# A change to a kernel

A Trainium2 kernel in raw Bass. Each change is traced through the code before it is run; then its result is given, and at the end why.

## The inputs

From the reference program:

~~~python
kernel_name = 'mk_adaln_attn_ffn_d1_seqx_r8_8a01f5'
~~~

The reference program's inputs, by name, type and shape:

~~~text
x: float32 [64, 32, 512]
itok_B_0_15: int32 [64]
itok_B_0_7: int32 [64]
L0_cond_weights: float32 [16, 32, 32]
L0_attn_Wq: float32 [512, 512]
L0_attn_Wk: float32 [128, 512]
L0_attn_Wv: float32 [128, 512]
L0_attn_Wo: float32 [512, 512]
L0_cond2_W: float32 [512, 512]
L0_cond2_Wr: float32 [8, 512]
L0_cond2_A: float32 [8, 16, 512]
L0_cond2_B: float32 [8, 512, 16]
L0_ffn_W: float32 [512, 512]
L0_ffn_bias: float32 [512]
L0_ffn_A: float32 [16, 16, 512]
L0_ffn_Bf: float32 [16, 512, 16]
L0_ffn_coeffs: float32 [16]
L0_ffn_scales: float32 [16]
~~~

## The kernel

This version passes the check below. Parts that the changes do not touch are left out, as marked.

~~~python
from contextlib import ExitStack
import concourse.bass as bass
from concourse import mybir
import numpy as np
P = 128
NSEQ, S, D = 64, 32, 512
SEQ_PER_TILE = P // S
TILES = NSEQ // SEQ_PER_TILE
PAIRS = TILES // 2
SLOTS = 2 * SEQ_PER_TILE
HKV, REP, HD = 8, 4, 16
C = D // P
QKV = D + 2 * HKV * HD
E2, R2 = 8, 16
EF = 16
ROUT = E2 * R2 + E2
FW = ROUT + D
HALF = FW // 2
OUT_A = HALF - ROUT
LANG_BIAS = 5.0
SCALING = 2.0
MASKED = -1.0e30
GATE_STEPS = 11
# ... lines 24 to 27 left out
ALU = mybir.AluOpType
ACT = mybir.ActivationFunctionType
AX = mybir.AxisListType
K_COS, K_SIN, K_MASK, K_IOTA, K_ID = 0, HD, 2 * HD, 2 * HD + S, 2 * HD + S + E2
K_ALL = K_ID + P
LOOP_FROM, LOOP_TO = 2, PAIRS - 2
def program(nc, x, xT, cond, lang, wcond, wqkv, wo, w2, a2r, b2, wf, af, bf, coeffs, scales, bias, consts, out):
# ... lines 35 to 38 left out
    with ctx:
        def sb(name, shape, dt=F32):
            return ctx.enter_context(nc.sbuf_tensor(name, shape, dt))
        def pb(name, shape):
            return ctx.enter_context(nc.psum_tensor(name, shape, F32))
        def sem(name):
            return ctx.enter_context(nc.semaphore(name))
        def pair_of(name, shape):
            return sb(name + "_hi", shape, F32R), sb(name + "_lo", shape, F32R)
# ... lines 48 to 54 left out
        wqkv_raw = sb("wqkv_raw", [P, C, QKV])
        wqkv_hi, wqkv_lo = pair_of("wqkv", [P, C, QKV])
        wo_raw = sb("wo_raw", [P, C, D])
        wo_hi, wo_lo = pair_of("wo", [P, C, D])
        w2_sb = sb("w2_sb", [P, C, D])
        wf_sb = sb("wf_sb", [P, C, D])
        wfull = sb("wfull", [P, C, D])
        a2r_sb = sb("a2r_sb", [P, C, ROUT])
        b2_sb = sb("b2_sb", [P, C, E2 * R2])
        af_sb = sb("af_sb", [P, 2, D])
        bf_sb = sb("bf_sb", [P, 2, D])
        cw = sb("cw", [P, 3, 2])
        bias_sb = sb("bias_sb", [P, D])
# ... lines 68 to 78 left out
        QT = sb("QT", [P, 2, SEQ_PER_TILE, REP, S])
        Kbd = sb("Kbd", [P, 2, HKV, P])
        Vbd = sb("Vbd", [P, 2, SEQ_PER_TILE, 2, 64])
        v_dram = nc.dram_tensor("v_scratch", [2, P, P], F32).ap()
# ... lines 83 to 92 left out
        lbias = sb("lbias", [P, E2])
        logits = sb("logits", [P, E2])
# ... lines 95 to 105 left out
        b_qkv = pb("b_qkv", [P, 1024])
        b_out0 = pb("b_out0", [P, 512])
        b_out1 = pb("b_out1", [P, 512])
        b_s = pb("b_s", [P, 512])
        b_pt = pb("b_pt", [P, 512])
        b_o = pb("b_o", [P, 512])
        b_out = [b_out0, b_out1]
        names = """const_in cond_in wqkv_in wo_in prep_in bias_in zeroed wqkv_h wqkv_l wo_h wo_l
            scaled wprod wfull_sb fused_sb fused_h fused_l a2r_h a2r_l
            mixed hT_h hT_l q_done kv_done rope_terms roped v_out qT kT qT_sb kT_sb
            scored masked maxed shifted expd summed inverted normed pT pT_sb pv oT_h oT_l
            wo_done x1_sum x1_h x1_l fin gate_steps gate_exp gated ghT ghT_h ghT_l fin2 y_sb
            xres_in ids_in sp_passed"""
        sm = {n: sem(n) for n in names.split()}
        x_in = [sem(f"x_in{t}") for t in range(2)]
        w_in = [sem(f"w_in{t}") for t in range(2)]
        v_scr = [sem(f"v_scr{t}") for t in range(2)]
        v_in = [sem(f"v_in{t}") for t in range(2)]
        k_in = [sem(f"k_in{t}") for t in range(2)]
        stored = [sem(f"stored{t}") for t in range(2)]
        def steps(engine, body):
            for i in range(-2, LOOP_FROM):
                body(i, i)
            with engine.Fori(LOOP_FROM, LOOP_TO) as i:
                body(i, LOOP_FROM)
            for i in range(LOOP_TO, PAIRS + 2):
                body(i, i)
        def pair(k):
            return 0 <= k < PAIRS
        block = ctx.enter_context(nc.Block())
        @block.sync
        def _(sp):
            sp.dma_start(cond_sb[0:1, :], cond.rearrange("(a n) -> a n", a=1)).then_inc(sm["cond_in"], 16)
            sp.dma_start(const[:, :], consts).then_inc(sm["const_in"], 16)
            sp.wait_ge(sm["cond_in"], 16)
            sp.wait_ge(sm["zeroed"], 3)
            def settled():
                sp.wait_ge(sm["cond_in"], 16)
            def load_x(n, t):
                settled()
                sp.dma_start(xt[:, t, :], x_t[2 * n + t]).then_inc(x_in[t], 16)
                for b in range(SEQ_PER_TILE):
                    at = 8 * n + 4 * t + b
                    which = sp.value_load(cond_sb[0:1, bass.ds(at, 1)], min_val=0, max_val=15)
                    sp.dma_start(wbd[S * b:S * b + S, t, S * b:S * b + S],
                                 wcond[bass.ds(which, 1)].rearrange("a c d -> (a c) d")).then_inc(w_in[t], 16)
            def spread_v(t):
                src = v_dram[t].rearrange("(k b) (h g d) -> k (b h) g d", b=SEQ_PER_TILE, h=2, g=4)
                for g in range(4):
                    dst = Vbd[S * g:S * g + S, t, :, :, HD * g:HD * g + HD]
                    sp.dma_start(dst.rearrange("p b h d -> p (b h) d"), src[:, :, g, :]).then_inc(v_in[t], 16)
            def passed():
                sp.sem_inc(sm["sp_passed"], 1)
            def v_to_dram(n, k, t):
                sp.wait_ge(sm["v_out"], 2 * n + t + 1)
                if k > 0:
                    passed()
                    sp.wait_ge(v_in[t], 64 * n)
                sp.dma_start(v_dram[t].rearrange("(k b) c -> b k c", b=SEQ_PER_TILE),
                             vst[:, t, :]).then_inc(v_scr[t], 16)
            def spread_k(n, k, t):
                sp.wait_ge(sm["kT_sb"], 2 * n + t + 1)
                for g in range(HKV):
                    r = slice(HD * g, HD * g + HD)
                    sp.dma_start(Kbd[r, t, g, :], kst[r, t, :]).then_inc(k_in[t], 16)
            def body(i, k):
# ... lines 172 to 180 left out
                if pair(k):
                    sp.wait_ge(v_scr[1], 16 * (i + 1))
                    if k > 0:
                        passed()
                        sp.wait_ge(sm["pv"], 8 * i)
                    spread_v(1)
                if pair(k - 2):
                    sp.wait_ge(sm["y_sb"], 2 * (2 * (i - 2) + 2))
                    settled()
# ... lines 190 to 203 left out
                if pair(k + 1):
                    sp.wait_ge(v_scr[0], 16 * (i + 2))
                    if k >= 0:
                        passed()
                        sp.wait_ge(sm["pv"], 8 * i + 4)
                    spread_v(0)
                    v_to_dram(i + 1, k + 1, 1)
                if pair(k - 1):
                    sp.wait_ge(sm["y_sb"], 2 * (2 * (i - 1) + 1))
# ... lines 213 to 221 left out
        def _(pool):
# ... lines 223 to 225 left out
            def subtract(dst, full, high, signal):
                nc.gpsimd.tensor_tensor(dst, full, high.bitcast(F32), ALU.subtract).then_inc(signal, 1)
            def shift(i, s):
                pool.wait_ge(sm["maxed"], 8 * i + s + 1)
                m = rowmax[:, s % 2, :].unsqueeze(2).broadcast_to([P, HKV, S])
                nc.gpsimd.tensor_tensor(att[:, s % 4], att[:, s % 4], m, ALU.subtract).then_inc(sm["shifted"], 1)
            def normalise(i, s):
                pool.wait_ge(sm["inverted"], 8 * i + s + 1)
                r = rowinv[:, s % 2, :].unsqueeze(2).broadcast_to([P, HKV, S])
                nc.gpsimd.tensor_tensor(att[:, s % 4], att[:, s % 4], r, ALU.mult).then_inc(sm["normed"], 1)
            def rope_sum(n, t):
                pool.wait_ge(sm["rope_terms"], 3 * (2 * n + t) + 3)
                nc.gpsimd.tensor_tensor(qk[:, :, :], rope_cos[:, :, :], rope_sin[:, :, :],
                                        ALU.add).then_inc(sm["roped"], 1)
            def x1_low(p, h):
                pool.wait_ge(sm["x1_h"], 2 * p + h + 1)
                subtract(x1_lo[:, 2 * h:2 * h + 2, :], x1[:, 2 * h:2 * h + 2, :],
                         x1_hi[:, 2 * h:2 * h + 2, :], sm["x1_l"])
            def fused_low(m):
                pool.wait_ge(sm["fused_h"], m + 1)
                if m < C:
                    subtract(fw_lo[:, m, ROUT:FW], fused[:, m % 2, :], fw_hi[:, m, ROUT:FW], sm["fused_l"])
                else:
                    subtract(bc_lo[:, :], fused[:, m % 2, :], bc_hi[:, :], sm["fused_l"])
            def body(i, k):
                for s in range(SLOTS):
                    if pair(k):
                        shift(i, s)
                    if s == 2 and pair(k + 1):
                        rope_sum(i + 1, 0)
                    if s == 7 and pair(k + 1):
                        rope_sum(i + 1, 1)
                    if s == 3 and pair(k - 1):
                        x1_low(i - 1, 0)
                    if pair(k):
                        normalise(i, s)
                    if s == 3 and pair(k - 1):
                        x1_low(i - 1, 1)
                    if k == 0 and s == 0:
                        pool.wait_ge(sm["wo_h"], 1)
                        subtract(wo_lo[:, :, :], wo_raw[:, :, :], wo_hi[:, :, :], sm["wo_l"])
                        pool.wait_ge(sm["a2r_h"], 1)
                        subtract(fw_lo[:, :, 0:ROUT], a2r_sb[:, :, :], fw_hi[:, :, 0:ROUT], sm["a2r_l"])
                    if k == 0 and 4 <= s:
# ... lines 270 to 272 left out
            steps(pool, body)
        @block.scalar
        def _(act):
            act.dma_start(wqkv_raw[:, 0:2, :], wqkv[:, 0:2, :]).then_inc(sm["wqkv_in"], 16)
            act.dma_start(wqkv_raw[:, 2:4, :], wqkv[:, 2:4, :]).then_inc(sm["wqkv_in"], 16)
            act.dma_start(wo_raw[:, :, :], wo).then_inc(sm["wo_in"], 16)
            for dst, src in ((af_sb[:, :, :], af), (bf_sb[:, :, :], bf), (wf_sb[:, :, :], wf),
                             (w2_sb[:, :, :], w2), (b2_sb[:, :, :], b2), (a2r_sb[:, :, :], a2r),
                             (cw[:, 0, :], coeffs), (cw[:, 1, :], scales)):
                act.dma_start(dst, src).then_inc(sm["prep_in"], 16)
            act.dma_start(bias_sb[:, :], bias.rearrange("(a n) -> a n", a=1).broadcast_to([P, D])
                          ).then_inc(sm["bias_in"], 16)
            act.wait_ge(sm["wqkv_in"], 32)
            for c in range(C):
                nc.scalar.copy(wqkv_hi[:, c, :], wqkv_raw[:, c, :]).then_inc(sm["wqkv_h"], 1)
            def mix_high(n, t):
                act.wait_ge(sm["mixed"], 2 * n + t + 1)
                nc.scalar.copy(hT_hi[:, t].rearrange("p c n -> p (c n)"), b_mix[:, :]).then_inc(sm["hT_h"], 1)
            def value_copy(n, k, t):
                act.wait_ge(sm["kv_done"], 2 * n + t + 1)
                if k > 0:
                    act.wait_ge(v_scr[t], 16 * n)
                nc.scalar.copy(vst[:, t, :], b_qkv[:, D + P:D + 2 * P]).then_inc(sm["v_out"], 1)
            def qk_copy(n, k, t):
                act.wait_ge(sm["qT"], 2 * n + t + 1)
                src = b_qkv[:, 0:D].rearrange("p (r b s) -> p b r s", r=REP, b=SEQ_PER_TILE)
                nc.scalar.copy(QT[:, t], src).then_inc(sm["qT_sb"], 1)
                act.wait_ge(sm["kT"], 2 * n + t + 1)
                if k > 0:
                    act.wait_ge(k_in[t], 128 * n)
                nc.scalar.copy(kst[:, t, :], b_qkv[:, D:D + P]).then_inc(sm["kT_sb"], 1)
# ... lines 304 to 325 left out
            def fused_high(m):
                act.wait_ge(sm["fused_sb"], 2 * m + 2 if m < C else 2 * C + 1)
                dst = fw_hi[:, m, ROUT:FW] if m < C else bc_hi[:, :]
                nc.scalar.copy(dst, fused[:, m % 2, :]).then_inc(sm["fused_h"], 1)
            def body(i, k):
                for s in range(SLOTS):
# ... lines 332 to 364 left out
                        mix_high(i + 2, 0)
                    if s == 7 and pair(k + 1):
                        qk_copy(i + 1, k + 1, 1)
                    if s == 0 and k == 0:
                        act.wait_ge(sm["wo_in"], 16)
                        nc.scalar.copy(wo_hi[:, :, :], wo_raw[:, :, :]).then_inc(sm["wo_h"], 1)
                        act.wait_ge(sm["prep_in"], 16 * 8)
                        nc.scalar.copy(fw_hi[:, :, 0:ROUT], a2r_sb[:, :, :]).then_inc(sm["a2r_h"], 1)
                    if k == 0 and 4 <= s:
                        fused_high(s - 4)
# ... lines 375 to 378 left out
        def _(dve):
            def low(dst, full, high, signal):
                nc.vector.tensor_tensor(dst, full, high.bitcast(F32), ALU.subtract).then_inc(signal, 1)
            def mix_low(n, t):
                dve.wait_ge(sm["hT_h"], 2 * n + t + 1)
                low(hT_lo[:, t].rearrange("p c n -> p (c n)"), b_mix[:, :],
                    hT_hi[:, t].rearrange("p c n -> p (c n)"), sm["hT_l"])
            def rope_products(n, k, t):
                dve.wait_ge(sm["q_done"], 2 * n + t + 1)
                dve.wait_ge(sm["v_out"], 2 * n + t + 1)
                if k > 0 or t > 0:
                    dve.wait_ge(sm["roped"], 2 * n + t)
                heads = (D + P) // HD
                q = b_qkv[:, 0:D + P].rearrange("p (h d) -> p h d", d=HD)
                c_out = rope_cos[:, :, :].rearrange("p c (h d) -> p (c h) d", d=HD)
                s_out = rope_sin[:, :, :].rearrange("p c (h d) -> p (c h) d", d=HD)
                half = HD // 2
                nc.vector.tensor_tensor(c_out, q, cos.unsqueeze(1).broadcast_to([P, heads, HD]),
                                        ALU.mult).then_inc(sm["rope_terms"], 1)
                for lo, hi in ((0, half), (half, 0)):
                    nc.vector.tensor_tensor(s_out[:, :, lo:lo + half], q[:, :, hi:hi + half],
                                            sin[:, lo:lo + half].unsqueeze(1).broadcast_to([P, heads, half]),
                                            ALU.mult).then_inc(sm["rope_terms"], 1)
            def mask_and_max(i, k, s):
                dve.wait_ge(sm["scored"], 8 * i + s + 1)
                m = mask.unsqueeze(1).broadcast_to([P, HKV, S])
                nc.vector.tensor_tensor(att[:, s % 4], b_s[:, 0:HKV * S].rearrange("p (g k) -> p g k", g=HKV), m,
                                        ALU.add).then_inc(sm["masked"], 1)
                dve.wait_ge(sm["masked"], 8 * i + s + 1)
                nc.vector.tensor_reduce(rowmax[:, s % 2, :], att[:, s % 4], AX.X, ALU.max).then_inc(sm["maxed"], 1)
            def row_sums(i, s):
                dve.wait_ge(sm["expd"], 8 * i + s + 1)
                nc.vector.tensor_reduce(rowsum[:, s % 2, :], att[:, s % 4], AX.X, ALU.add).then_inc(sm["summed"], 1)
                dve.wait_ge(sm["summed"], 8 * i + s + 1)
                nc.vector.reciprocal(rowinv[:, s % 2, :], rowsum[:, s % 2, :]).then_inc(sm["inverted"], 1)
            def o_low(i, t):
                dve.wait_ge(sm["oT_h"], 2 * i + t + 1)
                src = b_o[:, :].rearrange("p (b r s) -> p r b s", b=SEQ_PER_TILE, r=REP)
                low(oT_lo[:, :, t], src, oT_hi[:, :, t], sm["oT_l"])
            def add_residual(p, h):
                dve.wait_ge(sm["wo_done"], 2 * p + h + 1)
                dve.wait_ge(sm["xres_in"], 16 * (p + 1))
                nc.vector.tensor_tensor(x1[:, 2 * h:2 * h + 2, :], b_out[h][:, :].rearrange("p (c n) -> p c n", c=2),
                                        xres[:, 2 * h:2 * h + 2, :], ALU.add).then_inc(sm["x1_sum"], 1)
            def gating(p, t):
                done = [GATE_STEPS * (2 * p + t)]
                def count(instruction):
                    done[0] = done[0] + 1
                    instruction.then_inc(sm["gate_steps"], 1)
                def step(instruction):
                    count(instruction)
                    dve.wait_ge(sm["gate_steps"], done[0])
                dve.wait_ge(sm["ids_in"], 16 * (p + 1))
                step(nc.vector.tensor_scalar(lbias[:, :], iota, ids[:, t:t + 1], LANG_BIAS, ALU.is_equal, ALU.mult))
                dve.wait_ge(sm["fin"], 2 * p + t + 1)
                step(nc.vector.tensor_tensor(logits[:, :], b_out0[:, E2 * R2:ROUT], lbias[:, :], ALU.add))
                nc.vector.tensor_copy(gs[:, 6:7], logits[:, 0:1])
                step(nc.vector.max(top8[:, :], logits[:, :]))
                count(nc.vector.tensor_tensor(gs[:, 0:1], top8[:, 1:2], top8[:, 0:1], ALU.subtract))
                step(nc.vector.max_index(idx8[:, :], top8[:, :], logits[:, :]))
                step(nc.vector.tensor_copy(idxf[:, :], idx8[:, 0:2]))
                count(nc.vector.tensor_scalar(first[:, :], iota, idxf[:, 0:1], None, ALU.is_equal))
                dve.wait_ge(sm["gate_exp"], 2 * p + t + 1)
                count(nc.vector.tensor_scalar(gs[:, 2:3], gs[:, 1:2], 1.0 / SCALING, 1.0 / SCALING, ALU.mult, ALU.add))
                step(nc.vector.tensor_scalar(second[:, :], iota, idxf[:, 1:2], gs[:, 1:2], ALU.is_equal, ALU.mult))
                count(nc.vector.reciprocal(gs[:, 3:4], gs[:, 2:3]))
                step(nc.vector.tensor_tensor(gates[:, :], first[:, :], second[:, :], ALU.add))
                nc.vector.scalar_tensor_tensor(out=gh[:, :].rearrange("p (e r) -> p e r", e=E2),
                                               in0=b_out0[:, 0:E2 * R2].rearrange("p (e r) -> p e r", e=E2),
                                               scalar=gs[:, 3:4], in1=gates[:, :].unsqueeze(2).broadcast_to([P, E2, R2]),
                                               op0=ALU.mult, op1=ALU.mult).then_inc(sm["gated"], 1)
            def gh_low(p, t):
                dve.wait_ge(sm["ghT_h"], 2 * p + t + 1)
                low(ghT_lo[:, :], b_mix[:, 0:P], ghT_hi[:, :], sm["ghT_l"])
            def finish(p, k, t):
                dve.wait_ge(sm["fin2"], 2 * p + t + 1)
                if k > 0:
                    dve.wait_ge(stored[t], 16 * p)
                nc.vector.tensor_tensor(y[:, t, 0:OUT_A], b_out0[:, ROUT:HALF], bias_sb[:, 0:OUT_A],
                                        ALU.add).then_inc(sm["y_sb"], 1)
                nc.vector.tensor_tensor(y[:, t, OUT_A:D], b_out1[:, 0:HALF], bias_sb[:, OUT_A:D],
                                        ALU.add).then_inc(sm["y_sb"], 1)
            def full_weight(m):
                dve.wait_ge(sm["wprod"], m + 1)
                nc.vector.tensor_tensor(wfull[:, m, :], b_out[m % 2][:, :], wf_sb[:, m, :],
                                        ALU.add).then_inc(sm["wfull_sb"], 1)
            def fused_weight(m):
                dve.wait_ge(sm["wprod"], C + m + 1)
                if m >= 2:
                    dve.wait_ge(sm["fused_l"], m - 1)
                nc.vector.tensor_copy(fused[:, m % 2, :], b_out[m % 2][:, :]).then_inc(sm["fused_sb"], 1)
                if m < C:
                    dve.wait_ge(sm["fused_sb"], 2 * m + 1)
                    block_m = fused[:, m % 2, P * m:P * m + P]
                    nc.vector.tensor_tensor(block_m, block_m, ident, ALU.add).then_inc(sm["fused_sb"], 1)
            def body(i, k):
                for s in range(SLOTS):
                    if pair(k):
                        mask_and_max(i, k, s)
                    if s == 7 and pair(k - 1):
                        finish(i - 1, k - 1, 0)
                    if s == 0 and pair(k - 2):
                        gating(i - 2, 1)
                    if s == 1 and pair(k - 2):
                        gh_low(i - 2, 1)
                    if s == 1 and pair(k - 1):
# ... lines 485 to 492 left out
                        o_low(i, 0)
                    if s == 7 and pair(k + 1):
                        rope_products(i + 1, k + 1, 1)
                    if pair(k):
                        row_sums(i, s)
                    if s == 1 and pair(k - 2):
                        finish(i - 2, k - 2, 1)
                    if s == 3 and pair(k - 1):
                        add_residual(i - 1, 1)
                    if s == 5 and pair(k - 1):
                        gating(i - 1, 0)
                    if s == 6 and pair(k - 1):
                        gh_low(i - 1, 0)
                    if s == 7 and pair(k + 2):
                        mix_low(i + 2, 0)
                    if k == 0 and s == 0:
                        dve.wait_ge(sm["prep_in"], 16 * 8)
                        nc.vector.tensor_tensor(cw[:, 2, :], cw[:, 0, :], cw[:, 1, :], ALU.mult).then_inc(sm["scaled"], 1)
                        dve.wait_ge(sm["scaled"], 1)
                        for e in range(2):
                            nc.vector.tensor_scalar(bf_sb[:, e, :], bf_sb[:, e, :], cw[:, 2, e:e + 1], None,
                                                    ALU.mult).then_inc(sm["scaled"], 1)
                    if k == 0 and s in (1, 2):
                        full_weight(2 * s - 2)
                        full_weight(2 * s - 1)
                    if k == 0 and s == 3:
                        fused_weight(0)
                    if k == 0 and s >= 4:
                        fused_weight(s - 3)
            dve.wait_ge(sm["const_in"], 16)
            dve.wait_ge(sm["bias_in"], 16)
            for c in range(C):
                dve.wait_ge(sm["wqkv_h"], c + 1)
                low(wqkv_lo[:, c, :], wqkv_raw[:, c, :], wqkv_hi[:, c, :], sm["wqkv_l"])
            steps(dve, body)
        @block.tensor
        def _(pe):
            def split_product(dst, chunks, first=True, final=True):
                for c, (sh, sl, mh, ml) in enumerate(chunks):
                    for n, (a, b) in enumerate(((sh, mh), (sh, ml), (sl, mh))):
                        last = nc.tensor.matmul(dst, a, b, start=(first and c == 0 and n == 0),
                                                stop=(final and c == len(chunks) - 1 and n == 2))
                return last
            def mix(n, t):
                pe.wait_ge(x_in[t], 16 * (n + 1))
                pe.wait_ge(w_in[t], 64 * (n + 1))
                for c in range(C):
                    last = nc.tensor.matmul(b_mix[:, P * c:P * c + P], xt[:, t, P * c:P * c + P], wbd[:, t, :],
                                            start=True, stop=True)
                last.then_inc(sm["mixed"], 1)
            def project_q(n, k, t, part):
                if part == 0:
                    pe.wait_ge(sm["hT_l"], 2 * n + t + 1)
                    if k > 0 or t > 0:
                        pe.wait_ge(sm["qT_sb"], 2 * n + t)
                chunks = [(hT_hi[:, t, c], hT_lo[:, t, c], wqkv_hi[:, c, 0:D], wqkv_lo[:, c, 0:D])
                          for c in (2 * part, 2 * part + 1)]
                last = split_product(b_qkv[:, 0:D], chunks, part == 0, part == 1)
                if part == 1:
                    last.then_inc(sm["q_done"], 1)
            def project_kv(n, k, t):
                if k > 0 or t > 0:
# ... lines 555 to 557 left out
            def transpose_qk(n, t):
                pe.wait_ge(sm["roped"], 2 * n + t + 1)
                for r in range(REP):
                    last = nc.tensor.transpose(b_qkv[:, P * r:P * r + P], qk[:, r, :], ident)
                last.then_inc(sm["qT"], 1)
                pe.wait_ge(sm["v_out"], 2 * n + t + 1)
                nc.tensor.transpose(b_qkv[:, D:D + P], qk[:, REP, :], ident).then_inc(sm["kT"], 1)
# ... lines 565 to 581 left out
            def values(i, k, s):
                t, b = s // SEQ_PER_TILE, s % SEQ_PER_TILE
                pe.wait_ge(sm["pT_sb"], 8 * i + s + 1)
                if b == 0:
                    pe.wait_ge(v_in[t], 64 * (i + 1))
                    if k > 0 or t > 0:
                        pe.wait_ge(sm["oT_l"], 2 * i + t)
                for h in range(2):
                    last = nc.tensor.matmul(b_o[64 * h:64 * h + 64, P * b:P * b + P], Vbd[:, t, b, h, :],
                                            PTs[:, s % 2, h, :], start=True, stop=True)
                last.then_inc(sm["pv"], 1)
            def output_projection(p, k, c):
                if c == 0:
                    if k > 0:
                        pe.wait_ge(sm["y_sb"], 4 * p)
                    else:
                        pe.wait_ge(sm["fused_sb"], 2 * C + 1)
                        pe.wait_ge(sm["wo_l"], 1)
                    pe.wait_ge(sm["oT_l"], 2 * p + 2)
                o = [(wo_hi[:, r, P * c:P * c + P], wo_lo[:, r, P * c:P * c + P],
                      oT_hi[:, r].rearrange("p t b s -> p (t b s)"), oT_lo[:, r].rearrange("p t b s -> p (t b s)"))
                     for r in range(REP)]
                last = split_product(b_out[c // 2][:, 256 * (c % 2):256 * (c % 2) + 256], o)
                if c % 2:
                    last.then_inc(sm["wo_done"], 1)
            def output_layers(p, k, t, part):
                if t == 0:
                    pe.wait_ge(sm["x1_sum"], 2 * p + 2)
                    pe.wait_ge(sm["x1_l"], 2 * p + part + 1)
                    if part == 0 and k == 0:
                        pe.wait_ge(sm["fused_l"], C + 1)
                        pe.wait_ge(sm["a2r_l"], 1)
                if part == 0 and t == 1:
                    pe.wait_ge(sm["y_sb"], 2 * (2 * p + 1))
                for c in (2 * part, 2 * part + 1):
                    tok = slice(P * t, P * t + P)
                    for n, (a, b) in enumerate(((x1_hi, fw_hi), (x1_hi, fw_lo), (x1_lo, fw_hi))):
                        for h in range(2):
                            last = nc.tensor.matmul(b_out[h][:, 0:HALF], a[:, c, tok], b[:, c, HALF * h:HALF * h + HALF],
                                                    start=(c == 0 and n == 0), stop=(c == C - 1 and n == 2))
                if part == 1:
                    last.then_inc(sm["fin"], 1)
            def transpose_gated(p, t):
                pe.wait_ge(sm["gated"], 2 * p + t + 1)
                nc.tensor.transpose(b_mix[:, 0:P], gh[:, :], ident).then_inc(sm["ghT"], 1)
            def add_experts(p, t):
                pe.wait_ge(sm["ghT_l"], 2 * p + t + 1)
                for n, (a, b) in enumerate(((ghT_hi, bc_hi), (ghT_hi, bc_lo), (ghT_lo, bc_hi))):
                    nc.tensor.matmul(b_out0[:, ROUT:HALF], a[:, :], b[:, 0:OUT_A], start=False, stop=(n == 2),
                                     skip_group_check=True)
                    last = nc.tensor.matmul(b_out1[:, 0:HALF], a[:, :], b[:, OUT_A:D], start=False, stop=(n == 2),
                                            skip_group_check=True)
                last.then_inc(sm["fin2"], 1)
            def update_product(m):
                if m == 0:
                    pe.wait_ge(sm["prep_in"], 16 * 8)
                    pe.wait_ge(sm["scaled"], 3)
                if m >= 2:
                    pe.wait_ge(sm["wfull_sb"], m - 1)
                for e in range(2):
                    last = nc.tensor.matmul(b_out[m % 2][:, :], af_sb[:, e, P * m:P * m + P], bf_sb[:, e, :],
                                            start=(e == 0), stop=(e == 1))
                last.then_inc(sm["wprod"], 1)
            def fused_product(m):
                pe.wait_ge(sm["wfull_sb"], C)
                if m >= 2:
                    pe.wait_ge(sm["fused_sb"], 2 * (m - 2) + 1)
                for c in range(C):
                    left = w2_sb[:, c, P * m:P * m + P] if m < C else b2_sb[:, c, :]
                    last = nc.tensor.matmul(b_out[m % 2][:, :], left, wfull[:, c, :], start=(c == 0), stop=(c == C - 1))
                last.then_inc(sm["wprod"], 1)
            def body(i, k):
                a_next, a_after, w_now, w_tail = pair(k + 1), pair(k + 2), pair(k - 1), pair(k - 2)
                for s in range(SLOTS):
# ... lines 656 to 665 left out
                    if s == 1:
# ... lines 667 to 670 left out
                        if late:
                            values(*before)
                        if w_tail:
                            add_experts(i - 2, 1)
                        if a_next:
                            if w_tail:
                                pe.wait_ge(sm["ghT_l"], 2 * (i - 2) + 2)
                            mix(i + 1, 1)
                        if k == 0:
                            update_product(0)
                            update_product(1)
                    if s == 2:
                        if w_now:
                            output_projection(i - 1, k - 1, 0)
                            output_projection(i - 1, k - 1, 1)
                        if k == 0:
                            update_product(2)
                            update_product(3)
                    if s == 3:
                        if w_now:
                            output_projection(i - 1, k - 1, 2)
# ... lines 692 to 704 left out
                    if s == 5:
                        if w_now:
                            output_layers(i - 1, k - 1, 0, 1)
                        if a_next:
                            project_q(i + 1, k + 1, 1, 1)
                        if k == 0:
                            fused_product(2)
                    if s == 6:
                        if a_next:
# ... lines 714 to 719 left out
                            fused_product(3)
                    if s == 7:
                        if w_now:
                            add_experts(i - 1, 0)
                        if a_after:
                            if w_now:
                                pe.wait_ge(sm["ghT_l"], 2 * (i - 1) + 1)
                            mix(i + 2, 0)
                        if late:
                            values(*before)
                        if w_now:
                            output_layers(i - 1, k - 1, 1, 0)
                            output_layers(i - 1, k - 1, 1, 1)
                        if k == 0:
                            fused_product(4)
                    if late and s not in (1, 6, 7):
                        values(*before)
                    if s == 7 and a_next:
                        transpose_qk(i + 1, 1)
            pe.wait_ge(sm["const_in"], 16)
            pe.wait_ge(sm["wqkv_l"], C)
            steps(pe, body)
_OUT = (NSEQ, S, D)
def kernel(x, itok_B_0_15, itok_B_0_7, L0_cond_weights, L0_attn_Wq, L0_attn_Wk, L0_attn_Wv, L0_attn_Wo,
# ... lines 744 to 747 left out
    def chunked(w, n=C):
        return np.ascontiguousarray(np.asarray(w).reshape(n, P, -1).transpose(1, 0, 2))
# ... lines 750 to 754 left out
    a2r = np.concatenate([a2, np.asarray(L0_cond2_Wr)], 0).T
    b2 = np.asarray(L0_cond2_B).transpose(1, 0, 2).reshape(D, E2 * R2)
    bf = np.asarray(L0_ffn_Bf).transpose(0, 2, 1).reshape(EF * 16, D)
# ... lines 758 to 763 left out
    consts[:, K_COS:K_COS + HD] = np.tile(np.concatenate([c, c], 1), (SEQ_PER_TILE, 1))
    consts[:, K_SIN:K_SIN + HD] = np.tile(np.concatenate([-s_, s_], 1), (SEQ_PER_TILE, 1))
    consts[:, K_MASK:K_MASK + S] = np.tile(np.triu(np.full((S, S), MASKED, np.float32), 1), (REP, 1))
# ... lines 767 to 789 left out
    for name, a in given.items():
        arrays[f"{name}_dram"] = a
        args[name] = nc.dram_tensor(f"{name}_dram", a.shape, mybir.dt.from_np(a.dtype), kind="ExternalInput").ap()
    out = nc.dram_tensor("out_dram", _OUT, F32, kind="ExternalOutput").ap()
# ... lines 794 to 797 left out
~~~

## The check

Each version is built for the chip and then run in the instruction-level simulator with its race detector on. The run must end, and the outputs must be finite and agree with the reference within bounds. A version can fail by a data race, a semaphore race, a deadlock, NaN or inf, wrong values, a read of memory that it has not written, or a refusal by the build. The simulator fills memory that was never written with NaN and refuses most reads of bytes that still belong to an earlier tile.

## Change 1, to the kernel above

~~~diff
--- before.py
+++ after.py
@@ -110,7 +110,11 @@
         b_pt = pb("b_pt", [P, 512])
         b_o = pb("b_o", [P, 512])
         b_out = [b_out0, b_out1]
-        names = """const_in cond_in wqkv_in wo_in prep_in bias_in zeroed wqkv_h wqkv_l wo_h wo_l
+        def output_banks(k, t):
+            if k == PAIRS - 1 and t == 1:
+                return [b_qkv[:, 0:512], b_qkv[:, 512:1024]]
+            return b_out
+        names = """const_in cond_in wqkv_in update_in wf_in w2_in wo_in a2r_in bias_in zeroed wqkv_h wqkv_l wo_h wo_l
             scaled wprod wfull_sb fused_sb fused_h fused_l a2r_h a2r_l
             mixed hT_h hT_l q_done kv_done rope_terms roped v_out qT kT qT_sb kT_sb
             scored masked maxed shifted expd summed inverted normed pT pT_sb pv oT_h oT_l
@@ -138,7 +142,7 @@
             sp.dma_start(cond_sb[0:1, :], cond.rearrange("(a n) -> a n", a=1)).then_inc(sm["cond_in"], 16)
             sp.dma_start(const[:, :], consts).then_inc(sm["const_in"], 16)
             sp.wait_ge(sm["cond_in"], 16)
-            sp.wait_ge(sm["zeroed"], 3)
+            sp.wait_ge(sm["zeroed"], 1)
             def settled():
                 sp.wait_ge(sm["cond_in"], 16)
             def load_x(n, t):
@@ -149,7 +153,9 @@
                     which = sp.value_load(cond_sb[0:1, bass.ds(at, 1)], min_val=0, max_val=15)
                     sp.dma_start(wbd[S * b:S * b + S, t, S * b:S * b + S],
                                  wcond[bass.ds(which, 1)].rearrange("a c d -> (a c) d")).then_inc(w_in[t], 16)
-            def spread_v(t):
+            def spread_v(k, t):
+                if k == 0 and t == 0:
+                    sp.wait_ge(sm["zeroed"], 3)
                 src = v_dram[t].rearrange("(k b) (h g d) -> k (b h) g d", b=SEQ_PER_TILE, h=2, g=4)
                 for g in range(4):
                     dst = Vbd[S * g:S * g + S, t, :, :, HD * g:HD * g + HD]
@@ -164,6 +170,8 @@
                 sp.dma_start(v_dram[t].rearrange("(k b) c -> b k c", b=SEQ_PER_TILE),
                              vst[:, t, :]).then_inc(v_scr[t], 16)
             def spread_k(n, k, t):
+                if k == 0 and t == 0:
+                    sp.wait_ge(sm["zeroed"], 2)
                 sp.wait_ge(sm["kT_sb"], 2 * n + t + 1)
                 for g in range(HKV):
                     r = slice(HD * g, HD * g + HD)
@@ -183,7 +191,7 @@
                     if k > 0:
                         passed()
                         sp.wait_ge(sm["pv"], 8 * i)
-                    spread_v(1)
+                    spread_v(k, 1)
                 if pair(k - 2):
                     sp.wait_ge(sm["y_sb"], 2 * (2 * (i - 2) + 2))
                     settled()
@@ -206,7 +214,7 @@
                     if k >= 0:
                         passed()
                         sp.wait_ge(sm["pv"], 8 * i + 4)
-                    spread_v(0)
+                    spread_v(k + 1, 0)
                     v_to_dram(i + 1, k + 1, 1)
                 if pair(k - 1):
                     sp.wait_ge(sm["y_sb"], 2 * (2 * (i - 1) + 1))
@@ -251,19 +259,22 @@
                 for s in range(SLOTS):
                     if pair(k):
                         shift(i, s)
+                    if s == 0 and pair(k - 1):
+                        normalise(i - 1, SLOTS - 1)
+                    if s > 0 and pair(k):
+                        normalise(i, s - 1)
                     if s == 2 and pair(k + 1):
                         rope_sum(i + 1, 0)
                     if s == 7 and pair(k + 1):
                         rope_sum(i + 1, 1)
                     if s == 3 and pair(k - 1):
                         x1_low(i - 1, 0)
-                    if pair(k):
-                        normalise(i, s)
                     if s == 3 and pair(k - 1):
                         x1_low(i - 1, 1)
-                    if k == 0 and s == 0:
-                        pool.wait_ge(sm["wo_h"], 1)
-                        subtract(wo_lo[:, :, :], wo_raw[:, :, :], wo_hi[:, :, :], sm["wo_l"])
+                    if k == 0 and s < C:
+                        pool.wait_ge(sm["wo_h"], s + 1)
+                        subtract(wo_lo[:, s, :], wo_raw[:, s, :], wo_hi[:, s, :], sm["wo_l"])
+                    if k == 0 and s == C:
                         pool.wait_ge(sm["a2r_h"], 1)
                         subtract(fw_lo[:, :, 0:ROUT], a2r_sb[:, :, :], fw_hi[:, :, 0:ROUT], sm["a2r_l"])
                     if k == 0 and 4 <= s:
@@ -273,17 +284,19 @@
             steps(pool, body)
         @block.scalar
         def _(act):
-            act.dma_start(wqkv_raw[:, 0:2, :], wqkv[:, 0:2, :]).then_inc(sm["wqkv_in"], 16)
-            act.dma_start(wqkv_raw[:, 2:4, :], wqkv[:, 2:4, :]).then_inc(sm["wqkv_in"], 16)
+            for c in range(C):
+                act.dma_start(wqkv_raw[:, c, :], wqkv[:, c, :]).then_inc(sm["wqkv_in"], 16)
+            for dst, src in ((af_sb[:, :, :], af), (bf_sb[:, :, :], bf), (cw[:, 0, :], coeffs), (cw[:, 1, :], scales)):
+                act.dma_start(dst, src).then_inc(sm["update_in"], 16)
+            act.dma_start(wf_sb[:, :, :], wf).then_inc(sm["wf_in"], 16)
+            act.dma_start(w2_sb[:, :, :], w2).then_inc(sm["w2_in"], 16)
+            act.dma_start(b2_sb[:, :, :], b2).then_inc(sm["w2_in"], 16)
             act.dma_start(wo_raw[:, :, :], wo).then_inc(sm["wo_in"], 16)
-            for dst, src in ((af_sb[:, :, :], af), (bf_sb[:, :, :], bf), (wf_sb[:, :, :], wf),
-                             (w2_sb[:, :, :], w2), (b2_sb[:, :, :], b2), (a2r_sb[:, :, :], a2r),
-                             (cw[:, 0, :], coeffs), (cw[:, 1, :], scales)):
-                act.dma_start(dst, src).then_inc(sm["prep_in"], 16)
+            act.dma_start(a2r_sb[:, :, :], a2r).then_inc(sm["a2r_in"], 16)
             act.dma_start(bias_sb[:, :], bias.rearrange("(a n) -> a n", a=1).broadcast_to([P, D])
                           ).then_inc(sm["bias_in"], 16)
-            act.wait_ge(sm["wqkv_in"], 32)
             for c in range(C):
+                act.wait_ge(sm["wqkv_in"], 16 * (c + 1))
                 nc.scalar.copy(wqkv_hi[:, c, :], wqkv_raw[:, c, :]).then_inc(sm["wqkv_h"], 1)
             def mix_high(n, t):
                 act.wait_ge(sm["mixed"], 2 * n + t + 1)
@@ -365,10 +378,11 @@
                         mix_high(i + 2, 0)
                     if s == 7 and pair(k + 1):
                         qk_copy(i + 1, k + 1, 1)
-                    if s == 0 and k == 0:
+                    if k == 0 and s < C:
                         act.wait_ge(sm["wo_in"], 16)
-                        nc.scalar.copy(wo_hi[:, :, :], wo_raw[:, :, :]).then_inc(sm["wo_h"], 1)
-                        act.wait_ge(sm["prep_in"], 16 * 8)
+                        nc.scalar.copy(wo_hi[:, s, :], wo_raw[:, s, :]).then_inc(sm["wo_h"], 1)
+                    if k == 0 and s == C:
+                        act.wait_ge(sm["a2r_in"], 16)
                         nc.scalar.copy(fw_hi[:, :, 0:ROUT], a2r_sb[:, :, :]).then_inc(sm["a2r_h"], 1)
                     if k == 0 and 4 <= s:
                         fused_high(s - 4)
@@ -384,6 +398,8 @@
                 low(hT_lo[:, t].rearrange("p c n -> p (c n)"), b_mix[:, :],
                     hT_hi[:, t].rearrange("p c n -> p (c n)"), sm["hT_l"])
             def rope_products(n, k, t):
+                if k == 0 and t == 0:
+                    dve.wait_ge(sm["const_in"], 16)
                 dve.wait_ge(sm["q_done"], 2 * n + t + 1)
                 dve.wait_ge(sm["v_out"], 2 * n + t + 1)
                 if k > 0 or t > 0:
@@ -420,7 +436,7 @@
                 dve.wait_ge(sm["xres_in"], 16 * (p + 1))
                 nc.vector.tensor_tensor(x1[:, 2 * h:2 * h + 2, :], b_out[h][:, :].rearrange("p (c n) -> p c n", c=2),
                                         xres[:, 2 * h:2 * h + 2, :], ALU.add).then_inc(sm["x1_sum"], 1)
-            def gating(p, t):
+            def gating(p, k, t):
                 done = [GATE_STEPS * (2 * p + t)]
                 def count(instruction):
                     done[0] = done[0] + 1
@@ -428,10 +444,11 @@
                 def step(instruction):
                     count(instruction)
                     dve.wait_ge(sm["gate_steps"], done[0])
+                low_bank = output_banks(k, t)[0]
                 dve.wait_ge(sm["ids_in"], 16 * (p + 1))
                 step(nc.vector.tensor_scalar(lbias[:, :], iota, ids[:, t:t + 1], LANG_BIAS, ALU.is_equal, ALU.mult))
                 dve.wait_ge(sm["fin"], 2 * p + t + 1)
-                step(nc.vector.tensor_tensor(logits[:, :], b_out0[:, E2 * R2:ROUT], lbias[:, :], ALU.add))
+                step(nc.vector.tensor_tensor(logits[:, :], low_bank[:, E2 * R2:ROUT], lbias[:, :], ALU.add))
                 nc.vector.tensor_copy(gs[:, 6:7], logits[:, 0:1])
                 step(nc.vector.max(top8[:, :], logits[:, :]))
                 count(nc.vector.tensor_tensor(gs[:, 0:1], top8[:, 1:2], top8[:, 0:1], ALU.subtract))
@@ -444,19 +461,22 @@
                 count(nc.vector.reciprocal(gs[:, 3:4], gs[:, 2:3]))
                 step(nc.vector.tensor_tensor(gates[:, :], first[:, :], second[:, :], ALU.add))
                 nc.vector.scalar_tensor_tensor(out=gh[:, :].rearrange("p (e r) -> p e r", e=E2),
-                                               in0=b_out0[:, 0:E2 * R2].rearrange("p (e r) -> p e r", e=E2),
+                                               in0=low_bank[:, 0:E2 * R2].rearrange("p (e r) -> p e r", e=E2),
                                                scalar=gs[:, 3:4], in1=gates[:, :].unsqueeze(2).broadcast_to([P, E2, R2]),
                                                op0=ALU.mult, op1=ALU.mult).then_inc(sm["gated"], 1)
             def gh_low(p, t):
                 dve.wait_ge(sm["ghT_h"], 2 * p + t + 1)
                 low(ghT_lo[:, :], b_mix[:, 0:P], ghT_hi[:, :], sm["ghT_l"])
             def finish(p, k, t):
+                if k == 0 and t == 0:
+                    dve.wait_ge(sm["bias_in"], 16)
                 dve.wait_ge(sm["fin2"], 2 * p + t + 1)
                 if k > 0:
                     dve.wait_ge(stored[t], 16 * p)
-                nc.vector.tensor_tensor(y[:, t, 0:OUT_A], b_out0[:, ROUT:HALF], bias_sb[:, 0:OUT_A],
+                banks = output_banks(k, t)
+                nc.vector.tensor_tensor(y[:, t, 0:OUT_A], banks[0][:, ROUT:HALF], bias_sb[:, 0:OUT_A],
                                         ALU.add).then_inc(sm["y_sb"], 1)
-                nc.vector.tensor_tensor(y[:, t, OUT_A:D], b_out1[:, 0:HALF], bias_sb[:, OUT_A:D],
+                nc.vector.tensor_tensor(y[:, t, OUT_A:D], banks[1][:, 0:HALF], bias_sb[:, OUT_A:D],
                                         ALU.add).then_inc(sm["y_sb"], 1)
             def full_weight(m):
                 dve.wait_ge(sm["wprod"], m + 1)
@@ -475,10 +495,14 @@
                 for s in range(SLOTS):
                     if pair(k):
                         mask_and_max(i, k, s)
+                    if s == 0 and pair(k - 1):
+                        row_sums(i - 1, SLOTS - 1)
+                    if s > 0 and pair(k):
+                        row_sums(i, s - 1)
                     if s == 7 and pair(k - 1):
                         finish(i - 1, k - 1, 0)
                     if s == 0 and pair(k - 2):
-                        gating(i - 2, 1)
+                        gating(i - 2, k - 2, 1)
                     if s == 1 and pair(k - 2):
                         gh_low(i - 2, 1)
                     if s == 1 and pair(k - 1):
@@ -493,34 +517,32 @@
                         o_low(i, 0)
                     if s == 7 and pair(k + 1):
                         rope_products(i + 1, k + 1, 1)
-                    if pair(k):
-                        row_sums(i, s)
                     if s == 1 and pair(k - 2):
                         finish(i - 2, k - 2, 1)
                     if s == 3 and pair(k - 1):
                         add_residual(i - 1, 1)
                     if s == 5 and pair(k - 1):
-                        gating(i - 1, 0)
+                        gating(i - 1, k - 1, 0)
                     if s == 6 and pair(k - 1):
                         gh_low(i - 1, 0)
                     if s == 7 and pair(k + 2):
                         mix_low(i + 2, 0)
-                    if k == 0 and s == 0:
-                        dve.wait_ge(sm["prep_in"], 16 * 8)
+                    if k == -1 and s == 0:
+                        dve.wait_ge(sm["update_in"], 16 * 4)
                         nc.vector.tensor_tensor(cw[:, 2, :], cw[:, 0, :], cw[:, 1, :], ALU.mult).then_inc(sm["scaled"], 1)
                         dve.wait_ge(sm["scaled"], 1)
                         for e in range(2):
                             nc.vector.tensor_scalar(bf_sb[:, e, :], bf_sb[:, e, :], cw[:, 2, e:e + 1], None,
                                                     ALU.mult).then_inc(sm["scaled"], 1)
-                    if k == 0 and s in (1, 2):
-                        full_weight(2 * s - 2)
-                        full_weight(2 * s - 1)
+                    if k == -1 and s in (3, 7):
+                        if s == 3:
+                            dve.wait_ge(sm["wf_in"], 16)
+                        full_weight(0 if s == 3 else 2)
+                        full_weight(1 if s == 3 else 3)
                     if k == 0 and s == 3:
                         fused_weight(0)
                     if k == 0 and s >= 4:
                         fused_weight(s - 3)
-            dve.wait_ge(sm["const_in"], 16)
-            dve.wait_ge(sm["bias_in"], 16)
             for c in range(C):
                 dve.wait_ge(sm["wqkv_h"], c + 1)
                 low(wqkv_lo[:, c, :], wqkv_raw[:, c, :], wqkv_hi[:, c, :], sm["wqkv_l"])
@@ -545,6 +567,8 @@
                     pe.wait_ge(sm["hT_l"], 2 * n + t + 1)
                     if k > 0 or t > 0:
                         pe.wait_ge(sm["qT_sb"], 2 * n + t)
+                if k == 0 and t == 0:
+                    pe.wait_ge(sm["wqkv_l"], 2 * part + 2)
                 chunks = [(hT_hi[:, t, c], hT_lo[:, t, c], wqkv_hi[:, c, 0:D], wqkv_lo[:, c, 0:D])
                           for c in (2 * part, 2 * part + 1)]
                 last = split_product(b_qkv[:, 0:D], chunks, part == 0, part == 1)
@@ -596,7 +620,7 @@
                         pe.wait_ge(sm["y_sb"], 4 * p)
                     else:
                         pe.wait_ge(sm["fused_sb"], 2 * C + 1)
-                        pe.wait_ge(sm["wo_l"], 1)
+                        pe.wait_ge(sm["wo_l"], C)
                     pe.wait_ge(sm["oT_l"], 2 * p + 2)
                 o = [(wo_hi[:, r, P * c:P * c + P], wo_lo[:, r, P * c:P * c + P],
                       oT_hi[:, r].rearrange("p t b s -> p (t b s)"), oT_lo[:, r].rearrange("p t b s -> p (t b s)"))
@@ -611,30 +635,31 @@
                     if part == 0 and k == 0:
                         pe.wait_ge(sm["fused_l"], C + 1)
                         pe.wait_ge(sm["a2r_l"], 1)
-                if part == 0 and t == 1:
+                if part == 0 and t == 1 and k < PAIRS - 1:
                     pe.wait_ge(sm["y_sb"], 2 * (2 * p + 1))
                 for c in (2 * part, 2 * part + 1):
                     tok = slice(P * t, P * t + P)
                     for n, (a, b) in enumerate(((x1_hi, fw_hi), (x1_hi, fw_lo), (x1_lo, fw_hi))):
                         for h in range(2):
-                            last = nc.tensor.matmul(b_out[h][:, 0:HALF], a[:, c, tok], b[:, c, HALF * h:HALF * h + HALF],
+                            last = nc.tensor.matmul(output_banks(k, t)[h][:, 0:HALF], a[:, c, tok], b[:, c, HALF * h:HALF * h + HALF],
                                                     start=(c == 0 and n == 0), stop=(c == C - 1 and n == 2))
                 if part == 1:
                     last.then_inc(sm["fin"], 1)
             def transpose_gated(p, t):
                 pe.wait_ge(sm["gated"], 2 * p + t + 1)
                 nc.tensor.transpose(b_mix[:, 0:P], gh[:, :], ident).then_inc(sm["ghT"], 1)
-            def add_experts(p, t):
+            def add_experts(p, k, t):
+                banks = output_banks(k, t)
                 pe.wait_ge(sm["ghT_l"], 2 * p + t + 1)
                 for n, (a, b) in enumerate(((ghT_hi, bc_hi), (ghT_hi, bc_lo), (ghT_lo, bc_hi))):
-                    nc.tensor.matmul(b_out0[:, ROUT:HALF], a[:, :], b[:, 0:OUT_A], start=False, stop=(n == 2),
+                    nc.tensor.matmul(banks[0][:, ROUT:HALF], a[:, :], b[:, 0:OUT_A], start=False, stop=(n == 2),
                                      skip_group_check=True)
-                    last = nc.tensor.matmul(b_out1[:, 0:HALF], a[:, :], b[:, OUT_A:D], start=False, stop=(n == 2),
+                    last = nc.tensor.matmul(banks[1][:, 0:HALF], a[:, :], b[:, OUT_A:D], start=False, stop=(n == 2),
                                             skip_group_check=True)
                 last.then_inc(sm["fin2"], 1)
             def update_product(m):
                 if m == 0:
-                    pe.wait_ge(sm["prep_in"], 16 * 8)
+                    pe.wait_ge(sm["update_in"], 16 * 4)
                     pe.wait_ge(sm["scaled"], 3)
                 if m >= 2:
                     pe.wait_ge(sm["wfull_sb"], m - 1)
@@ -643,7 +668,9 @@
                                             start=(e == 0), stop=(e == 1))
                 last.then_inc(sm["wprod"], 1)
             def fused_product(m):
-                pe.wait_ge(sm["wfull_sb"], C)
+                if m == 0:
+                    pe.wait_ge(sm["wfull_sb"], C)
+                    pe.wait_ge(sm["w2_in"], 32)
                 if m >= 2:
                     pe.wait_ge(sm["fused_sb"], 2 * (m - 2) + 1)
                 for c in range(C):
@@ -671,21 +698,18 @@
                         if late:
                             values(*before)
                         if w_tail:
-                            add_experts(i - 2, 1)
+                            add_experts(i - 2, k - 2, 1)
                         if a_next:
                             if w_tail:
                                 pe.wait_ge(sm["ghT_l"], 2 * (i - 2) + 2)
                             mix(i + 1, 1)
-                        if k == 0:
+                        if k == -1:
                             update_product(0)
                             update_product(1)
                     if s == 2:
                         if w_now:
                             output_projection(i - 1, k - 1, 0)
                             output_projection(i - 1, k - 1, 1)
-                        if k == 0:
-                            update_product(2)
-                            update_product(3)
                     if s == 3:
                         if w_now:
                             output_projection(i - 1, k - 1, 2)
@@ -707,6 +731,9 @@
                             output_layers(i - 1, k - 1, 0, 1)
                         if a_next:
                             project_q(i + 1, k + 1, 1, 1)
+                        if k == PAIRS:
+                            output_layers(i - 1, k - 1, 1, 0)
+                            output_layers(i - 1, k - 1, 1, 1)
                         if k == 0:
                             fused_product(2)
                     if s == 6:
@@ -720,24 +747,26 @@
                             fused_product(3)
                     if s == 7:
                         if w_now:
-                            add_experts(i - 1, 0)
+                            add_experts(i - 1, k - 1, 0)
                         if a_after:
                             if w_now:
                                 pe.wait_ge(sm["ghT_l"], 2 * (i - 1) + 1)
                             mix(i + 2, 0)
                         if late:
                             values(*before)
-                        if w_now:
+                        if w_now and k < PAIRS:
                             output_layers(i - 1, k - 1, 1, 0)
                             output_layers(i - 1, k - 1, 1, 1)
                         if k == 0:
                             fused_product(4)
+                        if k == -1:
+                            update_product(2)
+                            update_product(3)
                     if late and s not in (1, 6, 7):
                         values(*before)
                     if s == 7 and a_next:
                         transpose_qk(i + 1, 1)
             pe.wait_ge(sm["const_in"], 16)
-            pe.wait_ge(sm["wqkv_l"], C)
             steps(pe, body)
 _OUT = (NSEQ, S, D)
 def kernel(x, itok_B_0_15, itok_B_0_7, L0_cond_weights, L0_attn_Wq, L0_attn_Wk, L0_attn_Wv, L0_attn_Wo,
~~~

### Trace

1. The hunks in order:
- `output_banks(k, t)` picks `b_qkv` halves for k = 7, t = 1. `prep_in` splits into `update_in`, `wf_in`, `w2_in`, `a2r_in`.
- SP: the start waits `zeroed` 1. `spread_v` gains k and waits 3 at (0, 0). `spread_k` waits 2 at (0, 0).
- Pool: `normalise` moves to one slot later. `wo_lo` is made in four chunks, and the `a2r` low part moves to s == 4.
- ACT: `wqkv_raw` loads as four DMAs, and the copies wait `16 * (c + 1)`. The other loads are reordered and `wo_hi` is chunked.
- DVE: `const_in` and `bias_in` waits move, `row_sums` lags one slot, `gating`/`finish` use chosen banks, and the update work moves to k == -1.
- PE: `wqkv_l` wait moves, `wo_l` count becomes C, the last tile's `output_layers` goes to s == 5, and products move to k == -1.

2. Bank choice. PAIRS = 8. ROUT = 136, FW = 648, HALF = 324, OUT_A = 188. `b_qkv[:, 0:512]` and `[:, 512:1024]` are one 2 KiB bank each, and 324 columns fit.
At body k = 8, `output_layers(7, 7, 1, ...)` writes them. At k = 9, `gating(i - 2, 7, 1)`, `add_experts(7, 7, 1)` and `finish(7, 7, 1)` read or extend the same ones. In the Fori, k is 2, so k - 1 = 1 and k - 2 = 0 both give `b_out`. All four users agree.

3. Does something still read `b_qkv` when k = 8, s = 5 writes it? The last projection is pair 7 in body 6, whose final `transpose_qk(7, 1)` is read by `qk_copy(7, 7, 1)`. That signals `kT_sb`, SP's `spread_k` waits for it, and the scores of pair 7 need the resulting `Kbd`. The wait inside `scores` is left out. The data chain is in place, and PE works through all of pair 7 first.

4. The dropped `y_sb` wait for t = 1, k = 7 protected `b_out`, which that call no longer writes. `add_experts(7, 7, 0)` still extends `b_out` at s == 7 of body 8. `fin` reaches 2p + 2 perhaps before `gating(7, 7, 0)` waits for 2p + 1; both increments come from PE in order, so that wait still covers its own product.

5. `zeroed`: the three increments are on lines left out, so which memset is first is not visible. The use is consistent: 1 before `wbd`, 2 before `Kbd`, 3 before `Vbd`. `spread_v(0, 0)` precedes `spread_v(0, 1)` on SP.

6. Lagged softmax. Pool now runs shift(0), shift(1), normalise(0), shift(2), normalise(1). DVE runs mask(0), mask(1), row_sums(0), mask(2), row_sums(1).
Is `rowmax[:, s % 2]` overwritten early? mask(2) follows row_sums(0), which waits `expd` for slot 0, and the exponential follows shift(0). It is free.
Is `rowinv[:, 0]` overwritten early? row_sums(2) waits `expd` for slot 2, after shift(2), which Pool issues after normalise(0). Each Q7 core handles its own partitions in order, and `shifted` counts all cores. It is free.

7. Can the lag deadlock? normed(x) now needs scored(x + 1). PE must issue scores(x + 1) before the transpose of x; those body lines are left out. `values(*before)` at s == 1 must finish slot 7 of the previous pair, since `output_projection` at s == 2 needs `oT_l` 2p + 2. That places values two slots late, which leaves room. For pair 7, `normalise(7, 7)` and `row_sums(7, 7)` run at body k = 8, s = 0 without a shift. x1_low(1) at Pool s = 3 needs `add_residual` at DVE s = 3, which does not need normalise(3). No cycle is visible.

8. Update work. At k = -1: DVE s == 0 waits `update_in` 64 (four DMAs, the full total) and raises `scaled` to 3. PE s == 1 issues products 0, 1; DVE s == 3 makes wfull 0, 1; PE s == 7 issues 2, 3 after `wfull_sb` 1 and 2; DVE s == 7 makes 2, 3. `fused_product(0)` waits `wfull_sb` 4 and `w2_in` 32, the total of two DMAs. `wf_in`, `wo_in` and `a2r_in` have one DMA each. These counts are all complete ones.

9. `wo`: ACT raises `wo_h` at s = 0..3, Pool waits s + 1 and raises `wo_l` to 4, and PE waits C = 4. `a2r_h` comes at s = 4 and `a2r_l` after it, before `output_layers` at k = 1. The counts match.

10. `wqkv`. ACT issues
`act.dma_start(wqkv_raw[:, c, :], wqkv[:, c, :]).then_inc(sm["wqkv_in"], 16)`
four times with no wait between, then
`act.wait_ge(sm["wqkv_in"], 16 * (c + 1))`
before copying chunk c. Four transfers are in flight on one semaphore whose final value is 64.
At c = 0 the wait is 16. Does 16 mean chunk 0 has landed? The Trainium skill's DMA page says up to 16 engines each post their own +1, and nothing orders DMAs across engines. Fifteen increments of chunk 0 plus one early increment of chunk 1 make 16 while a sixteenth of chunk 0 is missing. The page describes exactly this for two DMAs sharing a semaphore: a wait for 16·(k + 1) can pass before DMA k has landed.
Does being issued by the same engine help? The page states that completion is not FIFO per issuing engine. Does an earlier wait on ACT cover it? The loop is the first thing after the DMA starts, and no other wait stands before it. The question stays open for c = 0, 1, 2; only c = 3 waits the full 64.

11. Comparison with the removed line: `act.wait_ge(sm["wqkv_in"], 32)` waited for the full total of two DMAs, so no partial count was met by mixed increments. Other multi-DMA semaphores also wait on totals: `w_in` 64 per round of four, `v_in` 64, `k_in` 128. The new waits of 16, 32 and 48 are the only visible ones below the total of several unordered outstanding DMAs.

12. Remaining: `project_q` for k = 0, t = 0 waits `wqkv_l` 2 then 4, raised by DVE in order. `project_kv` is partly left out. `const_in` is waited for by DVE in the first `rope_products`, before `mask` and `iota`; `bias_in` before the first `finish`. These close.

13. Weighing. The bank move, lagged softmax and weight preparation show no visible fault. The waits on `wqkv_in` at 16, 32 and 48 can be met by increments of different DMAs, and they stand at the very start of ACT's program. A race detector that follows increments should report a semaphore race there. The same flaw also leaves the read of `wqkv_raw` unordered with its DMA, but the wait itself is met first.

Verdict before the run: it fails with a semaphore race (chance of passing: 12 in 100).

### Result

The version failed with a semaphore race.

~~~text
SemaphoreRace: Activation (I-1316) waits for semaphore $102 wqkv_in >= 16, which can be met by Activation (I-1301) (incremented it to 16) and also by Activation (I-1304) (incremented it to 64): on hardware the wait may pass after either.
~~~

## Trying a fix

Step 10 found it. I-1316 is the copy loop's wait for 16 at c = 0; I-1301 and I-1304 are the first and last of the four `wqkv_raw` loads. Each chunk needs its own semaphore, which also cures the waits for 32 and 48 and keeps the chunked start.

~~~diff
--- before.py
+++ after.py
@@ -115,5 +115,5 @@
                 return [b_qkv[:, 0:512], b_qkv[:, 512:1024]]
             return b_out
-        names = """const_in cond_in wqkv_in update_in wf_in w2_in wo_in a2r_in bias_in zeroed wqkv_h wqkv_l wo_h wo_l
+        names = """const_in cond_in update_in wf_in w2_in wo_in a2r_in bias_in zeroed wqkv_h wqkv_l wo_h wo_l
             scaled wprod wfull_sb fused_sb fused_h fused_l a2r_h a2r_l
             mixed hT_h hT_l q_done kv_done rope_terms roped v_out qT kT qT_sb kT_sb
@@ -122,4 +122,5 @@
             xres_in ids_in sp_passed"""
         sm = {n: sem(n) for n in names.split()}
+        wqkv_in = [sem(f"wqkv_in{c}") for c in range(C)]
         x_in = [sem(f"x_in{t}") for t in range(2)]
         w_in = [sem(f"w_in{t}") for t in range(2)]
@@ -286,5 +287,5 @@
         def _(act):
             for c in range(C):
-                act.dma_start(wqkv_raw[:, c, :], wqkv[:, c, :]).then_inc(sm["wqkv_in"], 16)
+                act.dma_start(wqkv_raw[:, c, :], wqkv[:, c, :]).then_inc(wqkv_in[c], 16)
             for dst, src in ((af_sb[:, :, :], af), (bf_sb[:, :, :], bf), (cw[:, 0, :], coeffs), (cw[:, 1, :], scales)):
                 act.dma_start(dst, src).then_inc(sm["update_in"], 16)
@@ -297,5 +298,5 @@
                           ).then_inc(sm["bias_in"], 16)
             for c in range(C):
-                act.wait_ge(sm["wqkv_in"], 16 * (c + 1))
+                act.wait_ge(wqkv_in[c], 16)
                 nc.scalar.copy(wqkv_hi[:, c, :], wqkv_raw[:, c, :]).then_inc(sm["wqkv_h"], 1)
             def mix_high(n, t):
~~~

Each of the four semaphores has one DMA and one full wait for 16, so no other load can meet it. The DVE reads of `wqkv_raw` stay behind `wqkv_h`. Three more semaphores are needed, a small risk against the 256 on the core, of which some are reserved. The other new DMA waits ask for totals. What remains is a fault hidden by this early stop, in the left-out order of the `zeroed` memsets or of the lagged softmax; the printed chains look complete. Chance of passing: 80 in 100.

The patched version passed the check.

The pass confirms that the shared count was the fault, and it shows no second one in the simulator; the patched version was not run on a chip. The patch cures the race: each chunk's copy waits for its own load, and no order among the loads is added. It gives up only three semaphores, and none of the chunked start. The printed lines show no further place with the same slip. The order of the `zeroed` memsets stays unseen.

## Why change 1 failed

The deciding rule is on the Trainium skill's DMA page: a transfer's engines each post their own +1, completion is not FIFO per issuing engine, and a partial count on a shared semaphore does not show which DMA landed. Before the change, `act.wait_ge(sm["wqkv_in"], 32)` asked for the full total of both loads before any copy.

A chip would be exposed too: the page reports stale data read on trn2 in this pattern. This kernel on a chip: not run.

The trace in hindsight. Steps 10 and 11 decided it, and both hold. The message names the load that brings the count to 64, where step 10 used chunk 1 for its example; both are the same fault. Step 5 left the order of the `zeroed` increments open, and steps 3, 6 and 7 leaned on left-out lines that hold the scores, the exponentials and parts of `body`; "leaves room" in step 7 was a guess. The patched version keeps all those parts and passed, so the check found no fault in them, though no run tested any of them alone. The unordered read of `wqkv_raw` in step 13 goes with the same repair.

To carry over. When a wait asks for less than the total of the DMAs that raise its semaphore, check that each DMA it does not count is ordered after the wait, or after the increments that it counts. Where neither holds, give each DMA, or each group of DMAs that is waited for as a whole, its own semaphore, since a partial count on a shared one does not show which transfer landed.
